# A change to a kernel

A Trainium2 kernel in raw Bass. Each change is traced through the code before it is run; then its result is given, and at the end why.

## The inputs

From the reference program:

~~~python
kernel_name = 'mk_prb_d2_jaxref_r8_3f9177'
~~~

The reference program's inputs, by name, type and shape:

~~~text
L0_attn_x: float32 [1, 2048, 128]
L0_attn_W_attn: float32 [3072, 128]
L0_attn_b_attn: float32 [3072]
L0_attn_W_proj: float32 [128, 1024]
L0_attn_b_proj: float32 [128]
L0_ffn_weight: float32 [128, 128]
L1_attn_ln1_g: float32 [128]
L1_attn_ln1_b: float32 [128]
L1_attn_Wd: float32 [128, 128]
L1_attn_bd: float32 [128]
L1_attn_Wbc: float32 [32, 128]
L1_attn_bbc: float32 [32]
L1_attn_A_log: float32 [128, 16]
L1_attn_D: float32 [128]
L1_attn_ln2_g: float32 [128]
L1_attn_ln2_b: float32 [128]
L1_attn_W1: float32 [512, 128]
L1_attn_b1: float32 [512]
L1_attn_W2: float32 [128, 512]
L1_attn_b2: float32 [128]
L1_ffn_gate_W: float32 [8, 128]
L1_ffn_w1_e: float32 [8, 128, 512]
L1_ffn_w3_e: float32 [8, 128, 512]
L1_ffn_w2_e: float32 [8, 512, 128]
L1_ffn_w1_s: float32 [8, 128, 64]
L1_ffn_w3_s: float32 [8, 128, 64]
L1_ffn_w2_s: float32 [8, 64, 128]
~~~

## The kernel

This version passes the check below. Parts that the changes do not touch are left out, as marked.

~~~python
from contextlib import ExitStack
import numpy as np
import concourse.bass as bass
from concourse import mybir
F32 = mybir.dt.float32
U16 = mybir.dt.uint16
F16 = mybir.dt.float16
I32 = mybir.dt.int32
ALU = mybir.AluOpType
ACT = mybir.ActivationFunctionType
AX_X = mybir.AxisListType.X
ds = bass.ds
P = 128
T = 2048
C = 128
H = 16
HD = 64
NP = H // 2
NT = T // P
CH = 512
NC4 = T // CH
BUDGET = int(T * 0.2) - 1
BIG = 1e30
EPS = 1e-5
HI_BITS = 15
LO_BITS = 16
BITS = HI_BITS + LO_BITS
PAIR_STEPS = 5
NS = 16
NE = 8
F = 512
def chunks(t):
    n = P * (t + 1)
    return [(c, min(c + CH, n)) for c in range(0, n, CH)]
def units(t):
    n = P * (t + 1)
    return [(c, min(c + 2 * CH, n)) for c in range(0, n, 2 * CH)]
def first_unit(t):
    return sum(H * len(units(u)) for u in range(t))
def first_chunk(t):
    return sum(H * len(chunks(u)) for u in range(t))
def first_mask_chunk(t):
    return sum(len(chunks(u)) for u in range(t))
def mask_steps(t):
    return 2 * (t + 1)
def searched(t):
    return P * (t + 1) > BUDGET
def build(nc, A, out):
    with ExitStack() as ctx:
        def sb(name, shape, dt=F32):
            return ctx.enter_context(nc.sbuf_tensor(name, shape, dt))
        def sem(name):
            return ctx.enter_context(nc.semaphore(name))
        wide = ctx.enter_context(nc.psum_tensor("wide", [P, 8 * CH], F32))
        banks = [wide[:, i * CH:(i + 1) * CH] for i in range(8)]
        q_dram = nc.dram_tensor("q_dram", [NP, P, T], F32).ap()
        q0_dram = nc.dram_tensor("q0_dram", [HD, T + 1], F32).ap()
        bc_dram = nc.dram_tensor("bc_dram", [2 * NS, T], F32).ap()
# ... lines 59 to 68 left out
        region = sb("region", [P, 15872])
        def part(at, n):
            return region[:, at:at + n]
# ... lines 72 to 84 left out
        at = 6 * T
# ... lines 86 to 112 left out
        L = sem
# ... lines 114 to 120 left out
        def halves(t):
            both = penalty[t % 3][:, 0:P * (t + 1)].bitcast(U16).rearrange("p (n two) -> p n two", two=2)
            return both[:, :, 0:1].rearrange("p n a -> p (n a)"), both[:, :, 1:2].rearrange("p n a -> p (n a)")
# ... lines 124 to 132 left out
        def evacuated(eng, n):
            if n in by_act:
                eng.wait_ge(s_pa, by_act.index(n) + 1)
            else:
                eng.wait_ge(s_pv_ev, by_dve.index(n) + 1)
# ... lines 138 to 169 left out
        def tiles(x):
            return x.rearrange("p (t c) -> p t c", t=NT)
        x1n, x1T = tiles(kv[:, 0:T]), kv[:, T:2 * T]
        xsT = kv[:, 2 * T:3 * T]
        delta, dxT = kv[:, 3 * T:4 * T], kv[:, 4 * T:5 * T]
        decay = [kv[:, (5 + i) * T:(6 + i) * T] for i in range(2)]
        acc = tiles(kv[:, 7 * T:8 * T])
# ... lines 177 to 179 left out
        ssmT = vv[:, 6 * T:7 * T]
        bcT = vv[:, 7 * T:8 * T]
        xaT = vv[:, 0:T]
        absz = vv[:, 2 * T:3 * T]
        hidT = vv[:, 0:4 * T].rearrange("p (f n) -> p f n", f=4)
        guT = [part(4 * CH * i, 4 * CH).rearrange("p (f n) -> p f n", f=4) for i in range(2)]
        w1b = [part(4096 + 1536 * i, F) for i in range(2)]
        w3b = [part(4608 + 1536 * i, F) for i in range(2)]
        w2b = [part(5120 + 1536 * i, F).rearrange("p (f c) -> p f c", f=4) for i in range(2)]
        silu = [part(7168 + CH * i, CH) for i in range(2)]
        w1m = part(8192, F)
        w2m = part(8704, F).rearrange("p (f c) -> p f c", f=4)
        wd, wbc, wg = part(9216, C), part(9344, 2 * NS), part(9376, NE)
        b2all = part(9384, C)
        x1 = tiles(part(9512, T))
        scr = part(11560, 8 * P)
# ... lines 196 to 206 left out
        sd2, rs2 = part(12832, NT), part(12848, NT)
        s_cw = L("s_cw")
        s_stat = L("s_stat")
# ... lines 210 to 212 left out
        s_te = L("s_te")
# ... lines 214 to 219 left out
        s_dx = L("s_dx")
# ... lines 221 to 228 left out
        s_ya = L("s_ya")
        s_h = L("s_h")
        s_si = L("s_si")
        s_gu = L("s_gu")
        s_eo = L("s_eo")
# ... lines 234 to 239 left out
        s_ac0 = L("s_ac0")
        s_gm = L("s_gm")
        s_yi = L("s_yi")
        STAT = 2 * NT + 2
        NW = 15
        @block.sync
        def _(sp):
            for dst, src in ((ident[:, :], A["c_ident"]), (until[:, :], A["c_until"]),
                             (from_last[:, :], A["c_last"]),
                             (bits[:, :], A["c_bits"]), (keep3[:, :], A["c_keep"])):
                sp.dma_start(dst, src).then_inc(s_cst, 16)
            sp.dma_start(xn, A["x"].rearrange("(t p) c -> p t c", p=P)).then_inc(s_x, 16)
            sp.dma_start(waT, A["W_attnT"]).then_inc(s_wa, 16)
# ... lines 253 to 261 left out
            for i in range(NP * NC4):
                p, c = divmod(i, NC4)
                n = prods.index(("q", p, c))
                evacuated(sp, n)
                sp.dma_start(q_dram[p, :, c * CH:(c + 1) * CH], q_stage[i % 2]).then_inc(s_qd[i % 2], 16)
                if p == 0:
                    sp.dma_start(q0_dram[:, 1 + c * CH:1 + (c + 1) * CH], q_stage[i % 2][0:HD, :]).then_inc(s_q0[i % 2], 16)
            def load_zf(t):
                if t > 0:
                    sp.wait_ge(s_fqk, first_mask_chunk(t))
                sp.dma_start(zf[0:HD, :], q0_dram[:, t * P:(t + 1) * P]).then_inc(s_zf, 16)
            def load_zq(t, h, par):
                if not (t == 0 and isinstance(h, int) and h < 2):
                    prev = first_unit(t) + len(units(t)) * (h - 1)
                    if isinstance(h, int) and h < 2:
                        prev = first_unit(t) - len(units(t - 1)) * (1 - h)
                    sp.wait_ge(s_qk, prev)
                pair = h // 2 if isinstance(h, int) else (h - par) // 2
                dst = zq[par][HD * par:HD * par + HD, :]
                src = q_dram[ds(pair, 1), HD * par:HD * par + HD, t * P:(t + 1) * P]
                sp.dma_start(dst, src.rearrange("a p n -> (a p) n")).then_inc(s_zq[par], 16)
            sp.wait_ge(s_q0z, 16)
            for i in range(2):
# ... lines 285 to 309 left out
            def weights(e, par):
                if not (isinstance(e, int) and e < 2):
                    sp.wait_ge(s_eo, NC4 * (e - 1))
                for dst, name in ((w1b[par], "w1"), (w3b[par], "w3")):
                    sp.dma_start(dst, A[name][ds(e, 1), :, :].rearrange("a p f -> (a p) f")).then_inc(s_w[par], 16)
                sp.dma_start(w2b[par], A["w2"][ds(e, 1), :, :].rearrange("a (f p) c -> (a p) f c", p=P)).then_inc(s_w[par], 16)
            def rows(n, j):
                if not (isinstance(n, int) and n < 2):
                    sp.wait_ge(s_bx, n - 1)
                sp.dma_start(rowB[j], bc_dram[ds(n, 1), :].to_broadcast([P, T])).then_inc(s_bb[j], 16)
                if not (isinstance(n, int) and n < 2):
                    sp.wait_ge(s_hc, n - 1)
                sp.dma_start(rowC[j], bc_dram[ds(NS + n, 1), :].to_broadcast([P, T])).then_inc(s_cb[j], 16)
# ... lines 323 to 365 left out
            def exempt(t):
                pool.wait_ge(s_fin, t - first_searched + 1)
                dg = penalty[t % 3][:, P * t:P * (t + 1)]
                nc.gpsimd.affine_select(out=dg, in_=dg, compare_op=ALU.not_equal, fill=0.0,
                                        base=0, pattern=[[-1, P]], channel_multiplier=1).then_inc(s_dg, 1)
# ... lines 371 to 377 left out
            def inputs(n, j):
                pool.wait_ge(s_bb[j], 16 * (n // 2 + 1) if isinstance(n, int) else 8 * (n - j) + 16)
                if not (isinstance(n, int) and n < 2):
                    pool.wait_ge(s_ya, n - 1)
                nc.gpsimd.tensor_tensor(state[j], dxT, rowB[j], ALU.mult).then_inc(s_bx, 1)
# ... lines 383 to 389 left out
        def _(act):
# ... lines 391 to 411 left out
            def exps(t, h, par, u):
                a, b = units(t)[u]
                if u == 0:
                    act.wait_ge(s_mb, H * t + h + 1)
                    if t > 0 or not isinstance(h, int) or h >= 2:
                        act.wait_ge(s_rec, H * t + h - 1)
                x = logit[par][:, a:b]
                nc.scalar.activation(x, x, ACT.Exp, bias=bias[:, par:par + 1], scale=-1.0,
                                     accum_out=part_sums[:, 2 * par + u:2 * par + u + 1]).then_inc(s_exp, 1)
            def all_exps(t, h, par):
                for u in range(len(units(t))):
                    exps(t, h, par, u)
            def copy(t, h, c):
                k = len(chunks(t))
                a, b = chunks(t)[c]
                i = first_chunk(t) + k * h + c
                act.wait_ge(s_tr, i + 1)
                if c >= 2 or not (t == 0 and isinstance(h, int) and h == 0):
                    act.wait_ge(s_pvc, i - 1 if c >= 2 else i - c)
                nc.scalar.activation(probsT[c % 2][:, 0:b - a], banks[4 + c % 2][:, 0:b - a], ACT.Copy).then_inc(s_cp, 1)
            def copies(t, h):
                for c in range(len(chunks(t))):
                    copy(t, h, c)
            def outs(t, h, par):
                act.wait_ge(s_pvc, first_chunk(t) + len(chunks(t)) * (h + 1))
                act.wait_ge(s_rec, H * t + h + 1)
                if t > 0:
                    act.wait_ge(s_yt, 2 * t)
                nc.scalar.activation(y[:, ds(h * HD, HD)], banks[6 + par][:, 0:HD], ACT.Copy,
                                     scale=rsum[:, par:par + 1]).then_inc(s_y, 1)
            def sides(t):
                n = P * (t + 1)
                act.wait_ge(s_low, t - first_searched + 1)
                nc.scalar.activation(side[:, 0:n], penalty[t % 3][:, 0:n], ACT.Sign, bias=low, scale=-1.0,
                                     accum_out=balance).then_inc(s_side, 1)
            def mask_relu(t):
                for c, (a, b) in enumerate(chunks(t)):
                    act.wait_ge(s_fqk, first_mask_chunk(t) + c + 1)
                    if c == 0 and t >= 3:
                        act.wait_ge(s_ttr, first_unit(t - 2))
                        if searched(t - 3):
                            act.wait_ge(s_dg, t - 3 - first_searched + 1)
                    nc.scalar.activation(penalty[t % 3][:, a:b], banks[c][:, 0:b - a], ACT.Relu, scale=-1.0).then_inc(s_relu, 1)
            def mask_copy(t):
                for c, (a, b) in enumerate(chunks(t)):
                    act.wait_ge(s_fmm, first_mask_chunk(t) + c + 1)
                    nc.scalar.activation(penalty[t % 3][:, a:b], banks[c][:, 0:b - a], ACT.Copy).then_inc(s_fcp, 1)
            def upper_halves(t):
                n = P * (t + 1)
                act.wait_ge(s_big, t + 1)
                if searched(t - 1):
                    act.wait_ge(s_fin, t - first_searched)
                nc.scalar.activation(half[:, 0:n], halves(t)[1], ACT.Copy).then_inc(s_half, 1)
# ... lines 465 to 468 left out
            for t in range(NT):
                def head(h, par, t=t):
                    for c in range(len(chunks(t))):
                        copy(t, h, c)
                        if c % 2 == 1 or c == len(chunks(t)) - 1:
                            exps(t, h + 1, 1 - par, c // 2)
                    outs(t, h, par)
                def two_heads(p):
                    head(2 * p, 0)
                    head(2 * p + 1, 1)
# ... lines 479 to 499 left out
                for b in range(2):
                    act.wait_ge(s_yt, 2 * t + b + 1)
                    nc.scalar.activation(yT[:, b * CH:(b + 1) * CH], banks[4 + b][:, :], ACT.Copy).then_inc(s_yc, 1)
                act.wait_ge(s_pr, t + 1)
                if t > 0:
                    act.wait_ge(s_res, t)
                nc.scalar.activation(yP, banks[4][:, 0:P], ACT.Copy).then_inc(s_yp, 1)
            def from_banks(done, dst, first_bank, **affine):
                for b in range(NC4):
                    act.wait_ge(s_tp, done + b + 1)
                    nc.scalar.activation(dst[:, b * CH:(b + 1) * CH], banks[first_bank + b][:, :],
                                         ACT.Identity if affine else ACT.Copy, **affine).then_inc(s_te, 1)
            def root(n):
                act.wait_ge(s_stat, STAT * n + 2 * NT + 1)
                nc.scalar.activation(sd2, sd2, ACT.Sqrt).then_inc(s_sq, 1)
            act.wait_ge(s_cw, 16 * NW)
            from_banks(0, x1.rearrange("p t c -> p (t c)"), 0)
            root(0)
            root(1)
            from_banks(4, x1T, 4)
            from_banks(8, xsT, 0, bias=ln1b, scale=ln1g)
            act.wait_ge(s_gt, 2)
            nc.scalar.activation(prob, prob, ACT.Exp).then_inc(s_ge, 1)
            nc.scalar.activation(rate, rate, ACT.Exp).then_inc(s_sp, 1)
            for c in range(NC4):
                cols = slice(c * CH, (c + 1) * CH)
                act.wait_ge(s_dl, c + 1)
                nc.scalar.activation(delta[:, cols], banks[c][:, :], ACT.Identity, bias=bd).then_inc(s_z, 1)
            for c in range(NC4):
                cols = slice(c * CH, (c + 1) * CH)
                act.wait_ge(s_dl, NC4 + c + 1)
                nc.scalar.activation(bcT[0:2 * NS, cols], banks[4 + c][0:2 * NS, :], ACT.Identity,
                                     bias=bbc[0:2 * NS, :]).then_inc(s_z, 1)
            act.wait_ge(s_z, NC4)
            nc.scalar.activation(absz, delta, ACT.Abs).then_inc(s_sp, 1)
            act.wait_ge(s_sp, 2)
            nc.scalar.activation(absz, absz, ACT.Exp, scale=-1.0).then_inc(s_sp, 1)
            act.wait_ge(s_sp, 3)
            nc.scalar.activation(absz, absz, ACT.Ln, bias=until[:, P - 1:P]).then_inc(s_sp, 1)
            def decays(n, j):
                if not (isinstance(n, int) and n < 2):
                    act.wait_ge(s_sc, n - 1)
                nc.scalar.activation(decay[j], delta, ACT.Exp, scale=rate[:, ds(n, 1)]).then_inc(s_an, 1)
            def silus(e):
                for m in range(4 * NC4):
                    i = 4 * NC4 * e + m
                    act.wait_ge(s_h, i + 1)
                    if not (isinstance(e, int) and e == 0 and m < 2):
                        act.wait_ge(s_gu, i - 1)
                    nc.scalar.activation(silu[m % 2], banks[2 * (m % 2)][:, :], ACT.Silu).then_inc(s_si, 1)
            act.wait_ge(s_dx, 3)
            for e in range(2):
                for j in range(2):
                    decays(2 * e + j, j)
                silus(e)
            with act.Fori(1, NE // 2) as p:
                for par in range(2):
                    for j in range(2):
                        decays(4 * p + 2 * par + j, j)
                    silus(2 * p + par)
            silus(NE)
            from_banks(12, x1n.rearrange("p t c -> p (t c)"), 0)
            root(2)
            from_banks(16, xsT, 4, bias=ln2b, scale=ln2g)
            for i in range(4 * NC4):
                f, c = divmod(i, NC4)
                act.wait_ge(s_ml, i + 1)
                nc.scalar.activation(hidT[:, f, c * CH:(c + 1) * CH], banks[i % 4][:, :], ACT.Gelu,
                                     bias=b1[:, f:f + 1]).then_inc(s_ga, 1)
        @block.tensor
        def _(pe):
            pe.wait_ge(s_cst, 16 * 5)
            for b in range(4):
                for i in range(4):
                    t = 4 * b + i
                    pe.wait_ge(s_xn, t + 1)
                    last = nc.tensor.transpose(banks[b][:, i * P:(i + 1) * P], xn[:, t, :], ident[:, :])
                last.then_inc(s_xt, 1)
            pe.wait_ge(s_wa, 16)
            pe.wait_ge(s_xnT, 4)
            pe.wait_ge(s_ws, 1)
            for n, (kind, p, c) in enumerate(prods):
# ... lines 582 to 590 left out
                else:
                    w, x = wsT, xnT[:, cols]
                nc.tensor.matmul(banks[n % 8][:, :], w, x, start=True, stop=True).then_inc(s_proj, 1)
            pe.wait_ge(s_stageA, 2)
            pe.wait_ge(s_zpad, 2)
            def mask_scores(t):
                pe.wait_ge(s_zf, 16 * (t + 1))
                if t == 1:
                    pe.wait_ge(s_fcp, 1)
                k = len(units(t - 2)) if t > 1 else 0
                for c, (a, b) in enumerate(chunks(t)):
                    if t > 1 and c % 2 == 0:
                        pe.wait_ge(s_ttr, first_unit(t - 2) + k + min(c // 2 + 1, k))
                    nc.tensor.matmul(banks[c][:, 0:b - a], zf[0:HD, :], keysT[0:HD, 0, a:b],
                                     start=True, stop=True).then_inc(s_fqk, 1)
            def mask_sums(t):
                k = len(units(t - 2)) if t > 1 else 0
# ... lines 608 to 617 left out
                for c, (a, b) in enumerate(chunks(t)):
# ... lines 619 to 622 left out
                    if b > carried:
                        if carried <= a and t > 1:
                            pe.wait_ge(s_ttr, first_unit(t - 2) + 3 * k)
                        last = nc.tensor.matmul(banks[c][:, max(carried - a, 0):b - a], until[:, :], penalty[t % 3][:, max(a, carried):b],
                                                start=True, stop=True)
                    last.then_inc(s_fmm, 1)
            def scores(t, h, par, c):
                a, b = chunks(t)[c]
# ... lines 631 to 648 left out
                if c % 2 or c == len(chunks(t)) - 1:
                    last.then_inc(s_qk, 1)
            def weigh(t, h, par, ahead=None):
                k = len(chunks(t))
                base = first_chunk(t) + k * h
                def turn(c):
                    a, b = chunks(t)[c]
                    if c == 0 and t > 0:
                        pe.wait_ge(s_yp, t)
                    pe.wait_ge(s_cp, base + c if c == 0 and k % 2 else base + c - 1) if k > 1 or t > 0 or not isinstance(h, int) or h > 0 else None
                    if c % 2 == 0:
                        pe.wait_ge(s_exp, first_unit(t) + len(units(t)) * h + c // 2 + 1)
                    for i in range((b - a) // P):
                        last = nc.tensor.transpose(banks[4 + c % 2][:, i * P:(i + 1) * P],
                                                   logit[par][:, a + i * P:a + (i + 1) * P], ident[:, :])
                    last.then_inc(s_tr, 1)
                def sum_values(c):
                    a, b = chunks(t)[c]
                    pe.wait_ge(s_cp, base + c + 1)
                    if c == 0 and not (t == 0 and isinstance(h, int) and h < 2):
                        pe.wait_ge(s_y, H * t + h - 1)
                    for i in range((b - a) // P):
                        j = a // P + i
                        last = nc.tensor.matmul(banks[6 + par][:, 0:HD], probsT[c % 2][:, i * P:(i + 1) * P],
                                                values[:, j, ds(h * HD, HD)], start=(j == 0), stop=(j == t))
                    last.then_inc(s_pvc, 1)
                k_ahead = len(chunks(ahead[0])) if ahead else 0
                for c in range(k):
# ... lines 677 to 684 left out
            def turn_outputs(t):
                pe.wait_ge(s_y, H * (t + 1))
                pe.wait_ge(s_cp, first_chunk(t + 1))
                for b in range(2):
                    for i in range(4):
                        k = 4 * b + i
                        last = nc.tensor.transpose(banks[4 + b][:, i * P:(i + 1) * P], y[:, k * P:(k + 1) * P], ident[:, :])
                    last.then_inc(s_yt, 1)
            def project(t):
                pe.wait_ge(s_yc, 2 * (t + 1))
                for k in range(NP):
                    last = nc.tensor.matmul(banks[4][:, 0:P], wpT[:, k, :], yT[:, k * P:(k + 1) * P],
                                            start=(k == 0), stop=(k == NP - 1))
                last.then_inc(s_pr, 1)
            for t in range(2):
                mask_scores(t)
# ... lines 701 to 721 left out
            project(NT - 1)
            def turn_tiles(src, first_bank):
                for b in range(NC4):
                    for i in range(4):
                        last = nc.tensor.transpose(banks[first_bank + b][:, i * P:(i + 1) * P], src(4 * b + i), ident[:, :])
                    last.then_inc(s_tp, 1)
            pe.wait_ge(s_res, NT)
            turn_tiles(lambda t: resT[:, t * P:(t + 1) * P], 0)
            pe.wait_ge(s_ln, NT)
            turn_tiles(lambda t: x1n[:, t, :], 4)
            pe.wait_ge(s_ln, 2 * NT)
            pe.wait_ge(s_te, 4)
            turn_tiles(lambda t: xaT[:, t * P:(t + 1) * P], 0)
            pe.wait_ge(s_cw, 16 * NW)
            pe.wait_ge(s_te, 8)
            for t in range(NT):
                last = nc.tensor.matmul(banks[4][:, t * NE:(t + 1) * NE], x1T[:, t * P:(t + 1) * P], wg, start=True, stop=True)
            last.then_inc(s_lg, 1)
            pe.wait_ge(s_te, 12)
            for c in range(NC4):
                nc.tensor.matmul(banks[c][:, :], wd, xsT[:, c * CH:(c + 1) * CH], start=True, stop=True).then_inc(s_dl, 1)
            pe.wait_ge(s_gt, 1)
            for c in range(NC4):
                nc.tensor.matmul(banks[4 + c][0:2 * NS, :], wbc, xsT[:, c * CH:(c + 1) * CH],
                                 start=True, stop=True).then_inc(s_dl, 1)
            pe.wait_ge(s_z, 2 * NC4)
            def hidden(e, par, c):
                x = x1T[:, c * CH:(c + 1) * CH]
                for f in range(4):
                    m = 4 * c + f
                    if not (isinstance(e, int) and e == 0 and m < 2):
                        pe.wait_ge(s_gu, 4 * NC4 * e + m - 1)
                    cols = slice(f * P, (f + 1) * P)
                    nc.tensor.matmul(banks[2 * (m % 2)][:, :], w1b[par][:, cols], x, start=True, stop=True)
                    nc.tensor.matmul(banks[2 * (m % 2) + 1][:, :], w3b[par][:, cols], x, start=True, stop=True).then_inc(s_h, 1)
            def outputs(e, par, c):
                pe.wait_ge(s_gu, 4 * NC4 * e + 4 * (c + 1))
                if not (isinstance(e, int) and e == 0 and c < 2):
                    pe.wait_ge(s_ac, NC4 * e + c - 1)
                for i in range(4):
                    for f in range(4):
                        last = nc.tensor.matmul(banks[4 + c % 2][:, i * P:(i + 1) * P], guT[c % 2][:, f, i * P:(i + 1) * P],
                                                w2b[par][:, f, :], start=(f == 0), stop=(f == 3))
                last.then_inc(s_eo, 1)
            def expert(e, par):
                pe.wait_ge(s_w[par], 48 * (e // 2 + 1) if isinstance(e, int) else 24 * (e - par) + 48)
                for c in range(NC4):
                    hidden(e, par, c)
                    if c > 0:
                        outputs(e, par, c - 1)
                outputs(e, par, NC4 - 1)
            expert(0, 0)
            expert(1, 1)
            with pe.Fori(1, NE // 2) as p:
                expert(2 * p, 0)
                expert(2 * p + 1, 1)
            expert(NE, 0)
            pe.wait_ge(s_dx, 4)
            pe.wait_ge(s_gu, 4 * NC4 * (NE + 1))
            turn_tiles(lambda t: ssmT[:, t * P:(t + 1) * P], 0)
            pe.wait_ge(s_ln, 3 * NT)
            pe.wait_ge(s_ac, NC4 * (NE + 1))
            turn_tiles(lambda t: dxT[:, t * P:(t + 1) * P], 4)
            pe.wait_ge(s_te, 20)
            for i in range(4 * NC4):
                f, c = divmod(i, NC4)
                if i >= 4:
                    pe.wait_ge(s_ga, i - 3)
                nc.tensor.matmul(banks[i % 4][:, :], w1m[:, f * P:(f + 1) * P], xsT[:, c * CH:(c + 1) * CH],
                                 start=True, stop=True).then_inc(s_ml, 1)
            pe.wait_ge(s_ga, 4 * NC4)
            for c in range(NC4):
                for i in range(4):
                    t = 4 * c + i
                    for f in range(4):
                        last = nc.tensor.matmul(banks[4 + c][:, i * P:(i + 1) * P], hidT[:, f, t * P:(t + 1) * P],
                                                w2m[:, f, :], start=(f == 0), stop=(f == 3))
                last.then_inc(s_m2, 1)
        @block.vector
        def _(dve):
# ... lines 802 to 812 left out
            for t in range(NT):
                nc.vector.tensor_scalar(xn[:, t, :], xn[:, t, :], mv[:, t, 0:1], rstd[:, t:t + 1],
                                        ALU.subtract, ALU.mult).then_inc(s_xn, 1)
            dve.wait_ge(s_b, 48)
            nc.vector.tensor_scalar(bqn, bqk[:, 0:NP], -0.125, None, ALU.mult).then_inc(s_bq, 1)
            dve.wait_ge(s_wp, 48)
            nc.vector.tensor_scalar(wneg, wsT, 0.0, None, ALU.is_lt).then_inc(s_bq, 1)
            dve.wait_ge(s_bq, 2)
            nc.vector.scalar_tensor_tensor(out=wsT, in0=wsT, scalar=0.0, in1=wneg, op0=ALU.is_gt, op1=ALU.subtract).then_inc(s_ws, 1)
            for i, n in enumerate(by_dve):
# ... lines 823 to 825 left out
                if kind == "v":
                    nc.vector.tensor_tensor(values[:, t, cols], banks[n % 8][:, :], bv_all[:, cols], ALU.add).then_inc(s_pv_ev, 1)
                else:
                    nc.vector.scalar_tensor_tensor(out=resT[:, cols], in0=resT[:, cols], scalar=bp, in1=banks[n % 8][:, :],
# ... lines 830 to 849 left out
            def least(t, h, par):
                k = len(units(t))
                dve.wait_ge(s_ttr, first_unit(t) + k * (h + 1))
                nc.vector.tensor_reduce(bias[:, par:par + 1], mins[:, 4 * par:4 * par + k], AX_X, ALU.min).then_inc(s_mb, 1)
            def total(t, h, par):
                k = len(units(t))
                dve.wait_ge(s_exp, first_unit(t) + k * (h + 1))
                nc.vector.tensor_reduce(sums[:, par:par + 1], part_sums[:, 2 * par:2 * par + k], AX_X, ALU.add).then_inc(s_sum, 1)
            def recip(t, h, par):
                dve.wait_ge(s_sum, H * t + h + 1)
                if not (t == 0 and isinstance(h, int) and h < 2):
                    dve.wait_ge(s_y, H * t + h - 1)
                nc.vector.reciprocal(rsum[:, par:par + 1], sums[:, par:par + 1]).then_inc(s_rec, 1)
            PER = 3
            AT_FIRST = 1
            AT_HALF = 6
            AT_LAST = 2
            FIN = 5
            STEP_SUM = AT_FIRST + PER * BITS + AT_HALF + AT_LAST + FIN
            def search_base(t):
                return STEP_SUM * sum(searched(u) for u in range(t))
            def keep(t):
                return keep3[:, 0:1] if t == first_searched else keep3[:, 1:2]
            def search_first(t):
                nc.vector.memset(cand, float(1 << (HI_BITS - 1))).then_inc(s_srch, 1)
                dve.wait_ge(s_srch, search_base(t) + AT_FIRST)
                dve.wait_ge(s_half, t - first_searched + 1)
            def step_base(t, i):
                return search_base(t) + AT_FIRST + PER * i + (AT_HALF if i >= HI_BITS else 0)
            def step_count(t, i):
                n = P * (t + 1)
                dve.wait_ge(s_srch, step_base(t, i))
                nc.vector.tensor_scalar(flags[:, 0:n], half[:, 0:n], cand, None, ALU.is_lt, ALU.add, accum_out=count).then_inc(s_srch, 1)
            def step_compare(t, i):
                dve.wait_ge(s_srch, step_base(t, i) + 1)
                nc.vector.tensor_scalar(turn_up, count, keep(t), -0.5, ALU.is_lt, ALU.add).then_inc(s_srch, 1)
            def step_move(t, i):
                dve.wait_ge(s_srch, step_base(t, i) + 2)
                nc.vector.scalar_tensor_tensor(out=cand, in0=turn_up, scalar=bits[:, ds(i, 1)], in1=cand, op0=ALU.mult, op1=ALU.add).then_inc(s_srch, 1)
            def search_half(t):
# ... lines 890 to 897 left out
                nc.vector.scalar_tensor_tensor(out=half[:, 0:n], in0=half[:, 0:n], scalar=upper, in1=halves(t)[0],
                                               op0=ALU.is_equal, op1=ALU.mult).then_inc(s_srch, 1)
                dve.wait_ge(s_srch, at + 4)
                nc.vector.tensor_tensor(half[:, 0:n], half[:, 0:n], flags[:, 0:n], ALU.max).then_inc(s_srch, 1)
                nc.vector.memset(cand, float(1 << (LO_BITS - 1))).then_inc(s_srch, 1)
                dve.wait_ge(s_srch, at + 6)
            def search_last(t):
                at = search_base(t) + AT_FIRST + PER * BITS + AT_HALF
                dve.wait_ge(s_srch, at)
                nc.vector.tensor_scalar(upper, cand, -0.5, None, ALU.add).then_inc(s_srch, 1)
                dve.wait_ge(s_srch, at + 1)
                nc.vector.tensor_copy(low.bitcast(U16)[:, 0:1], upper).then_inc(s_srch, 1)
                dve.wait_ge(s_srch, at + 2)
                nc.vector.memset(need, 0.0).then_inc(s_low, 1)
            def rank_equals(t):
                n = P * (t + 1)
                at = search_base(t + 1) - FIN
                dve.wait_ge(s_side, t - first_searched + 1)
                nc.vector.tensor_scalar(rank[:, 0:n], side[:, 0:n], 0.0, None, ALU.is_equal).then_inc(s_srch, 1)
                dve.wait_ge(s_srch, at + 1)
                nc.vector.tensor_tensor_scan(rank[:, 0:n], rank[:, 0:n], rank[:, 0:n], 0.0, ALU.add, ALU.max).then_inc(s_srch, 1)
                dve.wait_ge(s_srch, at + 2)
            def prune(t):
# ... lines 921 to 923 left out
                dve.wait_ge(s_srch, at + 1)
                nc.vector.tensor_scalar(need, need, 0.5, keep3[:, 2 + t:3 + t], ALU.mult, ALU.add).then_inc(s_srch, 1)
                dve.wait_ge(s_srch, at + 2)
                nc.vector.scalar_tensor_tensor(out=rank[:, 0:n], in0=rank[:, 0:n], scalar=need, in1=side[:, 0:n],
# ... lines 928 to 930 left out
                if t + 1 < NT:
                    dve.wait_ge(s_fmm, first_mask_chunk(t + 2))
                nc.vector.scalar_tensor_tensor(out=pen, in0=rank[:, 0:n], scalar=BIG, in1=pen, op0=ALU.mult, op1=ALU.max).then_inc(s_fin, 1)
            for t in range(NT):
                ends = t + 1 < NT and searched(t + 1)
# ... lines 936 to 969 left out
                if t > 0:
                    dve.wait_ge(s_yp, t)
                    cols = slice((t - 1) * P, t * P)
                    nc.vector.tensor_tensor(resT[:, cols], resT[:, cols], yP, ALU.add).then_inc(s_res, 1)
                if ends:
                    rank_equals(t + 1)
# ... lines 976 to 991 left out
            for h in (H - 2, H - 1):
                total(NT - 1, h, h % 2)
                recip(NT - 1, h, h % 2)
            dve.wait_ge(s_yp, NT)
            cols = slice((NT - 1) * P, NT * P)
            nc.vector.tensor_tensor(resT[:, cols], resT[:, cols], yP, ALU.add).then_inc(s_res, 1)
            def layer_norm(n, src, dst):
                at = STAT * n
                for t in range(NT):
                    nc.vector.bn_stats(st2[:, t, :], src(t)).then_inc(s_stat, 1)
                for t in range(NT):
                    dve.wait_ge(s_stat, at + t + 1)
                    nc.vector.bn_aggr(mv2[:, t, :], st2[:, t, :]).then_inc(s_stat, 1)
                dve.wait_ge(s_stat, at + 2 * NT)
                nc.vector.tensor_scalar(sd2.rearrange("p (t o) -> p t o", o=1), mv2[:, :, 1:2], EPS, None, ALU.add).then_inc(s_stat, 1)
                dve.wait_ge(s_sq, n + 1)
                nc.vector.reciprocal(rs2, sd2).then_inc(s_stat, 1)
                dve.wait_ge(s_stat, at + STAT)
                for t in range(NT):
                    nc.vector.tensor_scalar(dst(t), src(t), mv2[:, t, 0:1], rs2[:, t:t + 1],
                                            ALU.subtract, ALU.mult).then_inc(s_ln, 1)
            dve.wait_ge(s_te, 4)
            layer_norm(0, lambda t: x1[:, t, :], lambda t: x1n[:, t, :])
            dve.wait_ge(s_ln, NT)
            layer_norm(1, lambda t: x1n[:, t, :], lambda t: xaT[:, t * P:(t + 1) * P])
            nc.vector.tensor_tensor(acc, x1, b2all.rearrange("p (o c) -> p o c", o=1).to_broadcast([P, NT, C]), ALU.add).then_inc(s_ac0, 1)
            dve.wait_ge(s_lg, 1)
            gates = [0]
            def gstep(ins):
                gates[0] += 1
                ins.then_inc(s_gt, 1)
                dve.wait_ge(s_gt, gates[0])
# ... lines 1024 to 1035 left out
                if e:
                    gstep(nc.vector.tensor_tensor(cmp[:, :, 0:e], prob[:, :, 0:e], mine.to_broadcast([P, NT, e]), ALU.is_ge))
                gstep(nc.vector.tensor_reduce(rnk[:, :, e:e + 1], cmp, AX_X, ALU.add))
            gstep(nc.vector.tensor_scalar(keptw, rnk, 2.0, 0.5, ALU.is_lt, ALU.mult))
            gstep(nc.vector.memset(gate, 0.5 / 8))
            gstep(nc.vector.tensor_tensor(gate[:, :, 0:NE], keptw, prob, ALU.mult))
            dve.wait_ge(s_sp, 4)
            nc.vector.scalar_tensor_tensor(out=delta, in0=delta, scalar=0.0, in1=absz, op0=ALU.max, op1=ALU.add).then_inc(s_dx, 1)
            dve.wait_ge(s_dx, 1)
            nc.vector.tensor_tensor(dxT, delta, xsT, ALU.mult).then_inc(s_dx, 1)
            nc.vector.scalar_tensor_tensor(out=ssmT, in0=xsT, scalar=dskip, in1=x1T, op0=ALU.mult, op1=ALU.add).then_inc(s_yi, 1)
            nc.vector.tensor_scalar(rate, rate, -1.0, None, ALU.mult).then_inc(s_dx, 1)
            dve.wait_ge(s_yi, 1)
            def scan(n, j, k):
                if k == 0:
                    dve.wait_ge(s_an, n + 1)
                    dve.wait_ge(s_bx, n + 1)
                    nc.vector.tensor_tensor_scan(state[j], decay[j], state[j], 0.0, ALU.mult, ALU.add).then_inc(s_sc, 1)
                elif k == 1:
                    dve.wait_ge(s_sc, n + 1)
                    dve.wait_ge(s_cb[j], 16 * (n // 2 + 1) if isinstance(n, int) else 8 * (n - j) + 16)
                    nc.vector.tensor_tensor(state[j], state[j], rowC[j], ALU.mult).then_inc(s_hc, 1)
                else:
                    dve.wait_ge(s_hc, n + 1)
                    dve.wait_ge(s_ya, n)
                    nc.vector.tensor_tensor(ssmT, ssmT, state[j], ALU.add).then_inc(s_ya, 1)
            def gated(e, c):
                if not (isinstance(e, int) and e == 0 and c < 2):
                    dve.wait_ge(s_eo, NC4 * e + c - 1)
                for f in range(4):
                    m = 4 * c + f
                    dve.wait_ge(s_si, 4 * NC4 * e + m + 1)
                    nc.vector.tensor_tensor(guT[c % 2][:, f, :], silu[m % 2], banks[2 * (m % 2) + 1][:, :], ALU.mult).then_inc(s_gu, 1)
            def add_up(e, c):
                dve.wait_ge(s_eo, NC4 * e + c + 1)
                if not (isinstance(e, int) and e == 0):
                    dve.wait_ge(s_ac, NC4 * (e - 1) + c + 1)
                for i in range(4):
                    t = 4 * c + i
                    last = nc.vector.scalar_tensor_tensor(
                        out=acc[:, t, :], in0=banks[4 + c % 2][:, i * P:(i + 1) * P],
                        scalar=gate[:, t, ds(e, 1)], in1=acc[:, t, :], op0=ALU.mult, op1=ALU.add)
                last.then_inc(s_ac, 1)
            def expert(e, scans):
                for c in range(NC4):
                    gated(e, c)
                    if c > 0:
                        add_up(e, c - 1)
                    for n, j, k in scans[c]:
                        scan(n, j, k)
                add_up(e, NC4 - 1)
            def steps(n):
                return [[(n, 0, 0), (n, 0, 1)], [(n + 1, 1, 0)], [(n, 0, 2), (n + 1, 1, 1)], [(n + 1, 1, 2)]]
            dve.wait_ge(s_ac0, 1)
            for e in range(2):
                expert(e, steps(2 * e))
            with dve.Fori(1, NE // 2) as p:
                expert(2 * p, steps(4 * p))
                expert(2 * p + 1, steps(4 * p + 2))
            expert(NE, [[]] * NC4)
            dve.wait_ge(s_ya, NS)
            nc.vector.memset(sd2, 0.0).then_inc(s_dx, 1)
            dve.wait_ge(s_dx, 4)
            dve.wait_ge(s_te, 16)
            layer_norm(2, lambda t: x1n[:, t, :], lambda t: dxT[:, t * P:(t + 1) * P])
            dve.wait_ge(s_ac, NC4 * (NE + 1))
            nc.vector.tensor_tensor(acc, acc, x1n, ALU.add).then_inc(s_ac0, 1)
            dve.wait_ge(s_ac0, 2)
            for c in range(NC4):
                dve.wait_ge(s_m2, c + 1)
                part4 = acc[:, 4 * c:4 * c + 4, :]
                nc.vector.tensor_tensor(part4, part4, banks[4 + c][:, :].rearrange("p (t c) -> p t c", t=4), ALU.add).then_inc(s_o, 1)
def constants():
    bits = np.concatenate([2.0 ** np.arange(n - 1, -1, -1) for n in (HI_BITS, LO_BITS)])
    bits = np.broadcast_to(bits.astype(np.float32), (P, BITS))
    keep = np.full((P, 2 + NT), BUDGET, np.float32)
    t3 = BUDGET // P
    keep[:, 0] = np.minimum(BUDGET, t3 * P + np.arange(P) + 1)
    for t in range(NT):
        keep[:, 2 + t] = keep[:, 0 if t == t3 else 1] - P * (t + 1) / 2
    return {"c_ident": np.eye(P, dtype=np.float32), "c_until": np.triu(np.ones((P, P), np.float32)),
            "c_last": np.eye(P, dtype=np.float32)[:, P - 1:] * np.ones((1, P), np.float32), "c_bits": bits, "c_keep": keep}
def layout(x):
    c = np.ascontiguousarray
    g = lambda n: np.asarray(x[n])
    X = g("L0_attn_x")[0]
# ... lines 1122 to 1137 left out
def kernel(**inputs):
    import concourse.bacc as bacc
    from concourse.bass_utils import run_bass_kernel_spmd
    arrays = layout(inputs)
    nc = bacc.Bacc("TRN2", target_bir_lowering=False, num_devices=1)
    aps = {n: nc.dram_tensor(n, a.shape, mybir.dt.from_np(a.dtype), kind="ExternalInput").ap() for n, a in arrays.items()}
    out = nc.dram_tensor("out", (1, T, C), F32, kind="ExternalOutput").ap()
    build(nc, aps, out)
    return run_bass_kernel_spmd(nc, [arrays], core_ids=[0]).results[0]["out"]
~~~

## The check

Each version is built for the chip and then run in the instruction-level simulator with its race detector on. The run must end, and the outputs must be finite and agree with the reference within bounds. A version can fail by a data race, a semaphore race, a deadlock, NaN or inf, wrong values, a read of memory that it has not written, or a refusal by the build. The simulator fills memory that was never written with NaN and refuses most reads of bytes that still belong to an earlier tile. The race detector takes semaphore waits and drains, with what follows from them, as order. Queue order serves between TensorE's matmuls and transposes, except in the row-tile case below; on another engine it does not order a compute instruction's write after an earlier compute instruction's read, whatever the distance. It also counts as data races, when nothing orders them, two engines on one PSUM bank and 32-partition quadrant, reads included; two matmuls from different row tiles of one tiling mode into one bank and quadrant; and two Pool instructions in which different Q7 cores both read or both write the same 16 partitions, the cores being counted from each operand's start partition. A wait on an engine's compute instruction covers its earlier compute instructions. Most reads of SBUF or PSUM bytes last written under another tensor's name are refused, padding included.

## Change 1, to the kernel above

~~~diff
--- before.py
+++ after.py
@@ -186,7 +186,7 @@
         w1b = [part(4096 + 1536 * i, F) for i in range(2)]
         w3b = [part(4608 + 1536 * i, F) for i in range(2)]
         w2b = [part(5120 + 1536 * i, F).rearrange("p (f c) -> p f c", f=4) for i in range(2)]
-        silu = [part(7168 + CH * i, CH) for i in range(2)]
+        silu = [part(at, CH) for at in (7168, 7168 + CH, 13000)]
         w1m = part(8192, F)
         w2m = part(8704, F).rearrange("p (f c) -> p f c", f=4)
         wd, wbc, wg = part(9216, C), part(9344, 2 * NS), part(9376, NE)
@@ -509,14 +509,25 @@
                     act.wait_ge(s_tp, done + b + 1)
                     nc.scalar.activation(dst[:, b * CH:(b + 1) * CH], banks[first_bank + b][:, :],
                                          ACT.Identity if affine else ACT.Copy, **affine).then_inc(s_te, 1)
+            def silus(e, chunks_of=range(NC4)):
+                for c in chunks_of:
+                    for f in range(4):
+                        m = 4 * c + f
+                        i = 4 * NC4 * e + m
+                        act.wait_ge(s_h, i + 1)
+                        if m >= 3:
+                            act.wait_ge(s_gu, i - 2)
+                        elif not (isinstance(e, int) and e == 0):
+                            act.wait_ge(s_gu, 4 * NC4 * e)
+                        nc.scalar.activation(silu[m % 3], banks[2 * (m % 3)][:, :], ACT.Silu).then_inc(s_si, 1)
             def root(n):
                 act.wait_ge(s_stat, STAT * n + 2 * NT + 1)
                 nc.scalar.activation(sd2, sd2, ACT.Sqrt).then_inc(s_sq, 1)
-            act.wait_ge(s_cw, 16 * NW)
             from_banks(0, x1.rearrange("p t c -> p (t c)"), 0)
             root(0)
             root(1)
             from_banks(4, x1T, 4)
+            act.wait_ge(s_cw, 16 * NW)
             from_banks(8, xsT, 0, bias=ln1b, scale=ln1g)
             act.wait_ge(s_gt, 2)
             nc.scalar.activation(prob, prob, ACT.Exp).then_inc(s_ge, 1)
@@ -530,6 +541,7 @@
                 act.wait_ge(s_dl, NC4 + c + 1)
                 nc.scalar.activation(bcT[0:2 * NS, cols], banks[4 + c][0:2 * NS, :], ACT.Identity,
                                      bias=bbc[0:2 * NS, :]).then_inc(s_z, 1)
+            silus(0, range(1))
             act.wait_ge(s_z, NC4)
             nc.scalar.activation(absz, delta, ACT.Abs).then_inc(s_sp, 1)
             act.wait_ge(s_sp, 2)
@@ -540,26 +552,20 @@
                 if not (isinstance(n, int) and n < 2):
                     act.wait_ge(s_sc, n - 1)
                 nc.scalar.activation(decay[j], delta, ACT.Exp, scale=rate[:, ds(n, 1)]).then_inc(s_an, 1)
-            def silus(e):
-                for m in range(4 * NC4):
-                    i = 4 * NC4 * e + m
-                    act.wait_ge(s_h, i + 1)
-                    if not (isinstance(e, int) and e == 0 and m < 2):
-                        act.wait_ge(s_gu, i - 1)
-                    nc.scalar.activation(silu[m % 2], banks[2 * (m % 2)][:, :], ACT.Silu).then_inc(s_si, 1)
             act.wait_ge(s_dx, 3)
             for e in range(2):
                 for j in range(2):
                     decays(2 * e + j, j)
-                silus(e)
+                silus(e, range(1 if e == 0 else 0, NC4))
             with act.Fori(1, NE // 2) as p:
                 for par in range(2):
                     for j in range(2):
                         decays(4 * p + 2 * par + j, j)
                     silus(2 * p + par)
-            silus(NE)
             from_banks(12, x1n.rearrange("p t c -> p (t c)"), 0)
+            silus(NE, range(2))
             root(2)
+            silus(NE, range(2, NC4))
             from_banks(16, xsT, 4, bias=ln2b, scale=ln2g)
             for i in range(4 * NC4):
                 f, c = divmod(i, NC4)
@@ -749,18 +755,20 @@
                 x = x1T[:, c * CH:(c + 1) * CH]
                 for f in range(4):
                     m = 4 * c + f
-                    if not (isinstance(e, int) and e == 0 and m < 2):
-                        pe.wait_ge(s_gu, 4 * NC4 * e + m - 1)
+                    if m >= 3:
+                        pe.wait_ge(s_gu, 4 * NC4 * e + m - 2)
+                    elif not (isinstance(e, int) and e == 0):
+                        pe.wait_ge(s_gu, 4 * NC4 * e)
                     cols = slice(f * P, (f + 1) * P)
-                    nc.tensor.matmul(banks[2 * (m % 2)][:, :], w1b[par][:, cols], x, start=True, stop=True)
-                    nc.tensor.matmul(banks[2 * (m % 2) + 1][:, :], w3b[par][:, cols], x, start=True, stop=True).then_inc(s_h, 1)
+                    nc.tensor.matmul(banks[2 * (m % 3)][:, :], w1b[par][:, cols], x, start=True, stop=True)
+                    nc.tensor.matmul(banks[2 * (m % 3) + 1][:, :], w3b[par][:, cols], x, start=True, stop=True).then_inc(s_h, 1)
             def outputs(e, par, c):
                 pe.wait_ge(s_gu, 4 * NC4 * e + 4 * (c + 1))
                 if not (isinstance(e, int) and e == 0 and c < 2):
                     pe.wait_ge(s_ac, NC4 * e + c - 1)
                 for i in range(4):
                     for f in range(4):
-                        last = nc.tensor.matmul(banks[4 + c % 2][:, i * P:(i + 1) * P], guT[c % 2][:, f, i * P:(i + 1) * P],
+                        last = nc.tensor.matmul(banks[6 + c % 2][:, i * P:(i + 1) * P], guT[c % 2][:, f, i * P:(i + 1) * P],
                                                 w2b[par][:, f, :], start=(f == 0), stop=(f == 3))
                 last.then_inc(s_eo, 1)
             def expert(e, par):
@@ -775,10 +783,11 @@
             with pe.Fori(1, NE // 2) as p:
                 expert(2 * p, 0)
                 expert(2 * p + 1, 1)
+            pe.wait_ge(s_ya, NS)
+            pe.wait_ge(s_gu, 4 * NC4 * NE)
+            turn_tiles(lambda t: ssmT[:, t * P:(t + 1) * P], 0)
+            pe.wait_ge(s_te, 16)
             expert(NE, 0)
-            pe.wait_ge(s_dx, 4)
-            pe.wait_ge(s_gu, 4 * NC4 * (NE + 1))
-            turn_tiles(lambda t: ssmT[:, t * P:(t + 1) * P], 0)
             pe.wait_ge(s_ln, 3 * NT)
             pe.wait_ge(s_ac, NC4 * (NE + 1))
             turn_tiles(lambda t: dxT[:, t * P:(t + 1) * P], 4)
@@ -995,25 +1004,32 @@
             dve.wait_ge(s_yp, NT)
             cols = slice((NT - 1) * P, NT * P)
             nc.vector.tensor_tensor(resT[:, cols], resT[:, cols], yP, ALU.add).then_inc(s_res, 1)
-            def layer_norm(n, src, dst):
-                at = STAT * n
+            def norm_stats(n, src):
                 for t in range(NT):
                     nc.vector.bn_stats(st2[:, t, :], src(t)).then_inc(s_stat, 1)
+            def norm_variance(n):
+                at = STAT * n
                 for t in range(NT):
                     dve.wait_ge(s_stat, at + t + 1)
                     nc.vector.bn_aggr(mv2[:, t, :], st2[:, t, :]).then_inc(s_stat, 1)
                 dve.wait_ge(s_stat, at + 2 * NT)
                 nc.vector.tensor_scalar(sd2.rearrange("p (t o) -> p t o", o=1), mv2[:, :, 1:2], EPS, None, ALU.add).then_inc(s_stat, 1)
+            def norm_apply(n, src, dst):
                 dve.wait_ge(s_sq, n + 1)
                 nc.vector.reciprocal(rs2, sd2).then_inc(s_stat, 1)
-                dve.wait_ge(s_stat, at + STAT)
+                dve.wait_ge(s_stat, STAT * (n + 1))
                 for t in range(NT):
                     nc.vector.tensor_scalar(dst(t), src(t), mv2[:, t, 0:1], rs2[:, t:t + 1],
                                             ALU.subtract, ALU.mult).then_inc(s_ln, 1)
+            def layer_norm(n, src, dst):
+                norm_stats(n, src)
+                norm_variance(n)
+                norm_apply(n, src, dst)
             dve.wait_ge(s_te, 4)
             layer_norm(0, lambda t: x1[:, t, :], lambda t: x1n[:, t, :])
             dve.wait_ge(s_ln, NT)
             layer_norm(1, lambda t: x1n[:, t, :], lambda t: xaT[:, t * P:(t + 1) * P])
+            dve.wait_ge(s_cw, 16 * NW)
             nc.vector.tensor_tensor(acc, x1, b2all.rearrange("p (o c) -> p o c", o=1).to_broadcast([P, NT, C]), ALU.add).then_inc(s_ac0, 1)
             dve.wait_ge(s_lg, 1)
             gates = [0]
@@ -1039,6 +1055,14 @@
             gstep(nc.vector.tensor_scalar(keptw, rnk, 2.0, 0.5, ALU.is_lt, ALU.mult))
             gstep(nc.vector.memset(gate, 0.5 / 8))
             gstep(nc.vector.tensor_tensor(gate[:, :, 0:NE], keptw, prob, ALU.mult))
+            def gated(e, c):
+                if not (isinstance(e, int) and e == 0 and c < 2):
+                    dve.wait_ge(s_eo, NC4 * e + c - 1)
+                for f in range(4):
+                    m = 4 * c + f
+                    dve.wait_ge(s_si, 4 * NC4 * e + m + 1)
+                    nc.vector.tensor_tensor(guT[c % 2][:, f, :], silu[m % 3], banks[2 * (m % 3) + 1][:, :], ALU.mult).then_inc(s_gu, 1)
+            gated(0, 0)
             dve.wait_ge(s_sp, 4)
             nc.vector.scalar_tensor_tensor(out=delta, in0=delta, scalar=0.0, in1=absz, op0=ALU.max, op1=ALU.add).then_inc(s_dx, 1)
             dve.wait_ge(s_dx, 1)
@@ -1059,13 +1083,6 @@
                     dve.wait_ge(s_hc, n + 1)
                     dve.wait_ge(s_ya, n)
                     nc.vector.tensor_tensor(ssmT, ssmT, state[j], ALU.add).then_inc(s_ya, 1)
-            def gated(e, c):
-                if not (isinstance(e, int) and e == 0 and c < 2):
-                    dve.wait_ge(s_eo, NC4 * e + c - 1)
-                for f in range(4):
-                    m = 4 * c + f
-                    dve.wait_ge(s_si, 4 * NC4 * e + m + 1)
-                    nc.vector.tensor_tensor(guT[c % 2][:, f, :], silu[m % 2], banks[2 * (m % 2) + 1][:, :], ALU.mult).then_inc(s_gu, 1)
             def add_up(e, c):
                 dve.wait_ge(s_eo, NC4 * e + c + 1)
                 if not (isinstance(e, int) and e == 0):
@@ -1073,12 +1090,13 @@
                 for i in range(4):
                     t = 4 * c + i
                     last = nc.vector.scalar_tensor_tensor(
-                        out=acc[:, t, :], in0=banks[4 + c % 2][:, i * P:(i + 1) * P],
+                        out=acc[:, t, :], in0=banks[6 + c % 2][:, i * P:(i + 1) * P],
                         scalar=gate[:, t, ds(e, 1)], in1=acc[:, t, :], op0=ALU.mult, op1=ALU.add)
                 last.then_inc(s_ac, 1)
             def expert(e, scans):
                 for c in range(NC4):
-                    gated(e, c)
+                    if not (isinstance(e, int) and e == 0 and c == 0):
+                        gated(e, c)
                     if c > 0:
                         add_up(e, c - 1)
                     for n, j, k in scans[c]:
@@ -1092,12 +1110,18 @@
             with dve.Fori(1, NE // 2) as p:
                 expert(2 * p, steps(4 * p))
                 expert(2 * p + 1, steps(4 * p + 2))
-            expert(NE, [[]] * NC4)
-            dve.wait_ge(s_ya, NS)
-            nc.vector.memset(sd2, 0.0).then_inc(s_dx, 1)
-            dve.wait_ge(s_dx, 4)
             dve.wait_ge(s_te, 16)
-            layer_norm(2, lambda t: x1n[:, t, :], lambda t: dxT[:, t * P:(t + 1) * P])
+            gated(NE, 0)
+            norm_stats(2, lambda t: x1n[:, t, :])
+            gated(NE, 1)
+            add_up(NE, 0)
+            norm_variance(2)
+            gated(NE, 2)
+            add_up(NE, 1)
+            norm_apply(2, lambda t: x1n[:, t, :], lambda t: dxT[:, t * P:(t + 1) * P])
+            gated(NE, 3)
+            add_up(NE, 2)
+            add_up(NE, 3)
             dve.wait_ge(s_ac, NC4 * (NE + 1))
             nc.vector.tensor_tensor(acc, acc, x1n, ALU.add).then_inc(s_ac0, 1)
             dve.wait_ge(s_ac0, 2)
~~~

### Trace

1. Hunks in order.
- `silu` becomes three slices of `region`: 7168, 7680, 13000, each 512 wide.
- ACT: `silus` takes a chunk range and uses `silu[m % 3]` and banks `2 * (m % 3)`. The `s_cw` wait moves behind `from_banks(4, ...)`.
- ACT: `silus(0, range(1))` is placed before the softplus chain; expert 0 later runs chunks 1 to 3.
- ACT tail: `from_banks(12)`, silus chunks 0-1, `root(2)`, silus chunks 2-3.
- PE: `hidden` uses banks 0-5 and `outputs` banks 6-7. The ssmT transposes move before `expert(NE, 0)`, and the wait on `s_dx` 4 goes.
- DVE: `layer_norm` is split into three, an `s_cw` wait is added before `acc`, `gated(0, 0)` moves up, and expert 8 is interleaved with norm 2. The `s_ya` wait and the `sd2` memset go.

2. Space and scope. 13000 + 512 = 13512, below 15872. The comprehension variable `at` does not leak, so later names are unchanged. The printed neighbours are `scr` 11560-12584, `sd2` 12832-12848 and `rs2` 12848-12864. Some nearby layout lines are left out, so nothing printed overlaps 13000 and nothing more can be said. The attention-stage owner of those bytes is followed by the chain `s_res` NT, `s_tp`, `s_te`, `s_dl`, `s_z`, `s_h` before silu m=2 writes.

3. Moved `s_cw` wait on ACT. Does anything before it read a loaded weight? `from_banks(0)` and `from_banks(4)` are plain Copy, and `root` uses `sd2` only. `ln1b` and `ln1g` first appear in `from_banks(8)`, behind the wait. `x1` spans 9512-11560, while the printed weights end at 9384 + 128 = 9512. DVE formerly inherited the load through `s_te` 4; it reads `b2all` in the `acc` instruction, which now has its own `s_cw` wait. PE keeps its wait before `wg`. No loaded operand is exposed.

4. Early chunk of expert 0. PE starts hidden after `s_z` 8, so ACT has emptied banks 0-3 (delta) and 4-7 (bcT). Items m=0,1,2 fill bank pairs 0/1, 2/3, 4/5. Item m=3 waits `s_gu` 1. ACT silu m=0..2 waits `s_h` 1..3; m=3 waits `s_gu` 1. DVE reaches `gated(0, 0)` after the gate steps, which need ACT's `s_ge`, issued earlier on ACT. DVE then produces `s_gu` 1 without needing anything from `s_sp`. ACT goes on to `s_sp` 4 and DVE resumes at that wait. There is no circle in the printed lines.
`guT[0]` is written at 0-2048 after `s_si` 1, which follows all earlier PE work. PE hidden needs `s_w[0]` 48; the SP lines that place `weights(0, 0)` are left out, and the function itself has no wait for e < 2.

5. Does chunk 0 run twice or not at all? ACT runs `range(1, NC4)` for e=0, so m=4 has i=4, waits `s_h` 5 and `s_gu` 2. DVE `expert` skips `gated` only for the integer e=0, c=0. In the Fori bodies e is not an int, so chunk 0 is gated there. The counts reach 16 for expert 0.

6. Rotation by three across experts. Sixteen is not a multiple of three: m=15 uses slot 0 and the next m=0 uses slot 0 too. Could m=0 overwrite unread data? PE and ACT both wait `s_gu` 4*NC4*e for m < 3, the whole previous expert. For m >= 3, PE waits 16e+m-2, which is item m-3 consumed; ACT's `i - 2` is the same count. DVE's multiply waits for `s_si`, so its `s_gu` also covers ACT's read of the even bank. On PE, `outputs(e-1, 3)` already waited `s_gu` 16e, so the stricter wait adds no stall cycle.

7. Output banks 6/7. `outputs(0, 0)` and `outputs(0, 1)` follow `s_z` 8. From c=2, `s_ac` NC4*e+c-1 is the add_up of the same parity. For e=8, c=0 it is 31, which is expert 7's c=2 on bank 6. `add_up` reads banks 6/7, agreeing with the writer.

8. Early ssmT transposes. Is ssmT final? Experts 0-7 carry steps n=0..15, each adding one to `s_ya`, and PE waits `s_ya` 16. Banks 0-3 were last read for expert 7, covered by `s_gu` 128. ACT finishes silus(7) and then evacuates with `s_tp` 13-16, giving `s_te` 16. PE waits `s_te` 16 before hidden(8), so the banks are read first. ACT's write to `x1n` follows the DVE reads of norm 1 through `s_ya`. Meanwhile DVE's `add_up(7, 3)` reads bank 7 only. Expert 8 still reads `x1T`, kv[T:2T], disjoint from `x1n`.

9. Removed `s_dx` 4. Its printed waiters were PE and DVE, both deleted. The memset value was always overwritten by the variance step. DVE has already waited `s_ya` n during the scans, and nothing on DVE touches ssmT afterwards. `s_dx` 3 for ACT is still reached by the three remaining increments.

10. Tail run on three engines. DVE: `s_te` 16, then `gated(8, 0)` with `s_eo` 31; stats raise `s_stat` 68 to 84; `gated(8, 1)` with `s_eo` 32; `add_up(8, 0)` with `s_eo` 33; variance raises `s_stat` to 101. ACT's m=4..7 wait at most `s_gu` 133, met inside `gated(8, 1)`. `root(2)` waits 34*2+33 = 101.
PE hidden(8,1) m=7 waits `s_gu` 133, then `outputs(8, 0)` waits 132 and gives `s_eo` 33. DVE's `gated(8, 2)` needs silus 8-11, issued by ACT after `root(2)`, which already has its count. PE hidden(8,2) needs up to `s_gu` 137, reached during `gated(8, 2)`. `outputs(8, 1)` gives `s_eo` 34 for `add_up(8, 1)`. `norm_apply` waits `s_sq` 3. `gated(8, 3)` waits `s_eo` 34, and the last two adds wait 35 and 36. The tail drains.

11. Norm 2 hazards on DVE. The Trainium skill's VectorE page says the DRAIN does not make a same-engine read-after-write safe. Here bn_aggr waits `s_stat` 68+t+1, the variance 100, and the apply 102. Write after read: `st2` and `sd2` were last read before `s_stat` 68, which was waited; `mv2` reads of norm 1 lie before many later waited DVE instructions. `dxT` is overwritten after Pool's last read, covered by `s_bx` 16 in scan(15).

12. dxT transposes into banks 4-7. Banks 4/5 now hold hidden products, last m=14 of expert 8; banks 6/7 hold outputs. `s_ac` 36 follows all gated and add_up instructions on DVE and, through `s_si`, ACT's reads. The MLP reuses banks 0-3 after the same wait and `s_te` 20. The PSUM page's rule to guard by bank and quadrant is met in each case.

13. Forecast: a pass. The riskiest new access is expert 8's hidden matmuls into banks 0-3 just after the ssmT transposes, closed by `pe.wait_ge(s_te, 16)`. The residual doubt is the unseen layout near 13000 and hidden SP or Pool lines that might rely on removed order.

Verdict before the run: it passes the check (chance of passing: 83 in 100).

### Result

The version passed the check.

## Why change 1 passed

A near version failed with a data race:

~~~text
RaceCondition: Single-core race (core 0)
READ(region) without proper synchronization with prior op WRITE(region) that updates s_cw to 96, but this READ only waited on s_cw >= 0. The prior op is SDMA packets on HWDGE queue of SP (qSPDynamicHW) engines 0,1,2,3,4,5,6,7,8,9,10,11,12,13,14,15 (#326 on engine 0).
Prior Instruction I-750 :  SP DMACopy out=[dt.float32@region_set+9384:[[15872, 128], [1, 128]]] in=[dt.float32@b2_set:[[0, 128], [1, 128]]] queue=qSPDynamicHW mode=Copy oob_is_err=True cce_op=AluOpType.bypass single_packet=False ant_dge_precooked=True  update:S[s_cw]+=16
[cut]
~~~

From that version to this one:

~~~diff
--- before.py
+++ after.py
@@ -1030,4 +1030,5 @@
             dve.wait_ge(s_ln, NT)
             layer_norm(1, lambda t: x1n[:, t, :], lambda t: xaT[:, t * P:(t + 1) * P])
+            dve.wait_ge(s_cw, 16 * NW)
             nc.vector.tensor_tensor(acc, x1, b2all.rearrange("p (o c) -> p o c", o=1).to_broadcast([P, NT, C]), ALU.add).then_inc(s_ac0, 1)
             dve.wait_ge(s_lg, 1)
~~~

The easiest place to break was DVE's read of `b2all` in the `acc` instruction. SP loads those bytes by DMA, counted on `s_cw`. Before the change, ACT waited `s_cw` 16 * 15 = 240 before `from_banks(0, ...)`, so DVE inherited the load through `s_te` 4. Now ACT takes that wait only after `from_banks(4, ...)`. Neither `s_te` 4 nor the `s_sq` counts from `root(0)` and `root(1)` carry it any longer. PE's own wait reaches DVE through `s_lg`, which DVE waits only after the `acc` instruction.

`dve.wait_ge(s_cw, 16 * NW)`, directly before the read, restores the order.

The near version differs by that line alone. Its message names the DMA write at `region_set+9384`, 128 wide, from `b2_set`, raising `s_cw` to 96, and a READ that waited on `s_cw >= 0`. Offset 9384 is `b2all`. The message does not print the reader, but the added line makes it very likely the `acc` addition.

The deciding rule comes from the check and from the Trainium skill's DMA page: only the completion semaphore's full count shows that the data has landed. The simulator pass itself settles nothing about a chip.

The trace in hindsight. The forecast was right. Step 3 decided it: it saw that DVE "formerly inherited the load through `s_te` 4" and closed the read with DVE's own `s_cw` wait. Step 13 ranked expert 8's matmuls after the ssmT transposes as riskiest, but the near run broke at the place step 3 had closed.

The recount agrees: `s_stat` 68, 84, 100, 101, 102; `s_gu` 133 and 137; `s_eo` 31 to 36; `s_ac` 36.

Step 2 (layout near 13000) and step 4 (where SP issues `weights(0, 0)`) rested on left-out lines. The pass settles both for the simulator, as it does step 13's doubt about hidden SP or Pool lines.

To carry over. When a DMA semaphore wait moves later on one engine, find every other engine that got the load's completion only through that engine's later increments, and check that before its first read of the loaded bytes each has its own wait or a wait on an increment that follows some engine's wait for the load.
